# A change to a kernel

A Trainium2 kernel in Tile. Each change is traced through the code before it is run; then its result is given, and at the end why.

## The inputs

From the reference program:

~~~python
kernel_name = 'mk_hybrid_d1_jaxref_r8_591ad9'
~~~

The reference program's inputs, by name, type and shape:

~~~text
L0_attn_a_hidden_states: float32 [8, 512, 128]
L0_attn_a_ln_weight: float32 [128]
L0_attn_a_ln_bias: float32 [128]
L0_attn_a_k_weight: float32 [512, 128]
L0_attn_a_q_weight: float32 [512, 128]
L0_attn_a_bias: float32 [128]
L0_attn_b_w_qkv: float32 [384, 128]
L0_attn_b_w_out: float32 [128, 128]
L0_ffn_gate_w: float32 [128, 8]
L0_ffn_gate_b: float32 [8]
L0_ffn_w1: float32 [8, 128, 512]
L0_ffn_b1: float32 [8, 512]
L0_ffn_w2: float32 [8, 512, 128]
L0_ffn_b2: float32 [8, 128]
L0_ffn_ws1: float32 [128, 512]
L0_ffn_bs1: float32 [512]
L0_ffn_ws2: float32 [512, 128]
L0_ffn_bs2: float32 [128]
~~~

## The kernel

This version passes the check below. Lines that stand in the diff are not repeated here, as marked.

~~~python
import math
from contextlib import ExitStack
import concourse.bass as bass
import concourse.tile as tile
from concourse import mybir
# ... lines 6 to 11 stand in the diff
PSUM = bass.MemoryType.PSUM
P = 128
NB = 8
# ... lines 15 to 21 stand in the diff
E = 8
HID = 512
# ... lines 24 to 29 stand in the diff
@with_exitstack
def model_kernel(
    ctx: ExitStack,
    tc: tile.TileContext,
    hidden: bass.AP,
    ln_w: bass.AP,
    ln_b: bass.AP,
    k_w: bass.AP,
    q_w: bass.AP,
    a_bias: bass.AP,
    w_qkv: bass.AP,
    w_out: bass.AP,
    gate_w: bass.AP,
    gate_b: bass.AP,
    w1: bass.AP,
    b1: bass.AP,
    w2: bass.AP,
    b2: bass.AP,
    ws1: bass.AP,
    bs1: bass.AP,
    ws2: bass.AP,
    bs2: bass.AP,
    out: bass.AP,
):
# ... lines 54 to 60 stand in the diff
    ps_one = ctx.enter_context(tc.tile_pool(name="ps_one", bufs=1, space=PSUM))
    def fixed(shape, name):
        return const.tile(shape, F32, tag=name, name=name)
    x = [fixed([P, T, P], f"x{b}") for b in range(NB)]
    for b in range(NB):
        nc.sync.dma_start(out=x[b], in_=hidden[b].rearrange("(p t) d -> p t d", t=T))
    kw = fixed([P, IC, P], "kw")
    nc.scalar.dma_start(out=kw, in_=k_w.rearrange("(p c) d -> p c d", c=IC))
    lnw_bc = fixed([P, P], "lnw_bc")
    nc.scalar.dma_start(out=lnw_bc, in_=ln_w.partition_broadcast(P))
    lnb_bc = fixed([P, P], "lnb_bc")
    nc.scalar.dma_start(out=lnb_bc, in_=ln_b.partition_broadcast(P))
    qw = fixed([P, IC, P], "qw")
    nc.scalar.dma_start(out=qw, in_=q_w.rearrange("(p c) d -> p c d", c=IC))
    bias_bc = fixed([P, P], "bias_bc")
    nc.scalar.dma_start(out=bias_bc, in_=a_bias.partition_broadcast(P))
    gw_sb = fixed([P, E], "gw_sb")
    nc.scalar.dma_start(out=gw_sb, in_=gate_w)
    gb_bc = fixed([P, E], "gb_bc")
    nc.scalar.dma_start(out=gb_bc, in_=gate_b.partition_broadcast(P))
# ... lines 81 to 96 stand in the diff
    nc.sync.dma_start(out=wout_rows, in_=w_out)
    ident = fixed([P, P], "ident")
    make_identity(nc, ident)
    def constant(value, name):
        t = fixed([P, 1], name)
        nc.gpsimd.memset(t, value)
        return t
    eps1 = constant(LN_EPS, "eps1")
    eps2 = constant(LN2_EPS, "eps2")
    one = constant(1.0, "one")
    alpha = (2.0 / math.pi) ** 1.125
    sq_bias = constant(alpha * math.pi / 4.0, "sq_bias")
    mask = fixed([P, NH, HD], "mask")
    nc.gpsimd.memset(mask, 1.0)
    nc.gpsimd.affine_select(
        out=mask, in_=mask, compare_op=ALU.is_ge, fill=0.0, base=0,
        pattern=[[-HD, NH], [0, HD]], channel_multiplier=1,
    )
    nc.gpsimd.affine_select(
        out=mask, in_=mask, compare_op=ALU.is_ge, fill=0.0, base=HD - 1,
        pattern=[[HD, NH], [0, HD]], channel_multiplier=-1,
    )
# ... lines 119 to 124 stand in the diff
        pt = ps_tr.tile([P, S], F32, tag="tr", name=f"tr_{name}")
        for j, src in enumerate(sources):
            nc.tensor.transpose(pt[:rows, j * P : j * P + n], src, ident[:n, :n])
        copy(dst, pt[:rows, : (len(sources) - 1) * P + n])
    def stats(mv, i0, xb, name):
        st = small.tile([P, T, 6], F32, tag="bnst", name=f"st_{name}")
        for t in range(T):
            nc.vector.bn_stats(st[:, t], xb[:, t])
            nc.vector.bn_aggr(mv[:, i0 + t], st[:, t])
    def inverse_std(mv, n, eps, name):
        std = small.tile([P, NT], F32, tag="std", name=f"std_{name}")
        nc.scalar.activation(std[:, :n], mv[:, :n, 1], AF.Sqrt, bias=eps)
        rstd = small.tile([P, NT], F32, tag="rstd", name=f"rstd_{name}")
        nc.vector.reciprocal(rstd[:, :n], std[:, :n])
        return rstd
    def normalise(dst, xb, mv, rstd, i0):
        for t in range(T):
            i = i0 + t
            nc.vector.tensor_scalar(
                dst[:, t], xb[:, t], mv[:, i, 0:1], rstd[:, i : i + 1],
                op0=ALU.subtract, op1=ALU.mult,
            )
    def inverse_norm(ss, n, name):
        nrm = small.tile([P, NT], F32, tag="std", name=f"nrm_{name}")
        nc.scalar.activation(nrm[:, :n], ss, AF.Sqrt)
        nc.vector.tensor_scalar_max(nrm[:, :n], nrm[:, :n], 1e-12)
# ... lines 151 to 169 stand in the diff
        xpool = c1.enter_context(tc.tile_pool(name="xpool", bufs=1))
        ksq = work.tile([P, IC, P], F32, tag="sq", name="ksq")
        nc.scalar.activation(ksq, kw, AF.Square)
        kss = small.tile([P, IC], F32, tag="kss", name="kss")
        nc.vector.tensor_reduce(kss, ksq, AX.X, ALU.add)
        rk = inverse_norm(kss, IC, "k")
        for c in range(IC):
            nc.vector.tensor_scalar_mul(kw[:, c], kw[:, c], rk[:, c : c + 1])
        kT = fixed([P, IC, P], "kT")
        transposed(
            kT.rearrange("p c i -> p (c i)"), [kw[:, c] for c in range(IC)], "k",
            nc.vector.tensor_copy,
        )
        n = GB * T
        def queries(g):
            q = qpool.tile([P, GB, T, P], F32, tag="q", name=f"q_{g}")
            mv = small.tile([P, n, 2], F32, tag="mv1", name=f"mv1_{g}")
            for j in range(GB):
                stats(mv, j * T, x[g * GB + j], f"a{g}_{j}")
            rstd = inverse_std(mv, n, eps1, f"a{g}")
            mv2 = small.tile([P, n, 2], F32, tag="mv2", name=f"mv2_{g}")
            for j in range(GB):
                mean = mv[:, j * T : (j + 1) * T, 0:1]
                nc.vector.tensor_sub(q[:, j], x[g * GB + j], mean.to_broadcast([P, T, P]))
                nc.vector.tensor_reduce(mean, q[:, j], AX.X, ALU.add)
                nc.vector.tensor_scalar_mul(mean, mean, 1.0 / P)
                normalise(q[:, j], q[:, j], mv, rstd, j * T)
                stats(mv2, j * T, q[:, j], f"a2{g}_{j}")
            rstd2 = inverse_std(mv2, n, eps2, f"a2{g}")
            ss = small.tile([P, n], F32, tag="ss", name=f"ss_{g}")
            for j in range(GB):
                normalise(q[:, j], q[:, j], mv2, rstd2, j * T)
                nc.gpsimd.tensor_mul(
                    q[:, j], q[:, j], lnw_bc[:, None, :].to_broadcast([P, T, P])
                )
                nc.gpsimd.tensor_add(
                    q[:, j], q[:, j], lnb_bc[:, None, :].to_broadcast([P, T, P])
                )
                sq = work.tile([P, T, P], F32, tag="sq", name=f"sq_{g}_{j}")
                nc.scalar.activation(sq, q[:, j], AF.Square)
                nc.vector.tensor_reduce(ss[:, j * T : (j + 1) * T], sq, AX.X, ALU.add)
            rq = inverse_norm(ss, n, f"q{g}")
            for j in range(GB):
                for t in range(T):
                    i = j * T + t
                    nc.vector.tensor_scalar_mul(q[:, j, t], q[:, j, t], rq[:, i : i + 1])
            for j in range(GB):
                b = g * GB + j
                nc.gpsimd.tensor_add(
                    x[b], x[b], bias_bc[:, None, :].to_broadcast([P, T, P])
                )
            return q
        halves = [slice(j * S, (j + 1) * S) for j in range(GB)]
        def scores(g, q):
            u = spool.tile([P, IC, GB * S], F32, tag="u", name=f"u_{g}")
            for j in range(GB):
                qT = work.tile([P, S], F32, tag="qT", name=f"qT_{g}_{j}")
                transposed(qT, [q[:, j, t] for t in range(T)], f"q{g}_{j}", nc.vector.tensor_copy)
                for c in range(IC):
                    s_ps = ps_mm.tile([P, S], F32, tag="mm", name=f"s_{g}_{j}_{c}")
                    nc.tensor.matmul(s_ps, lhsT=kT[:, c], rhs=qT, start=True, stop=True)
                    nc.vector.tensor_scalar(
                        u[:, c, halves[j]], s_ps, -S_MAX, S_MAX, op0=ALU.max, op1=ALU.min
                    )
            return u
        last = []
        def in_turn(*args, **kwargs):
            if not last:
                last.append(nc.scalar.activation(*args, **kwargs))
                return
            with tc.issue_after(last[-1].ins):
                last.append(nc.scalar.activation(*args, **kwargs))
        def weights(g, u):
            v = spool.tile([P, IC, GB * S], F32, tag="v", name=f"v_{g}")
            for h in halves:
                in_turn(v[:, :, h], u[:, :, h], AF.Ln, bias=one, scale=1.0)
            for h in halves:
                in_turn(u[:, :, h], u[:, :, h], AF.Ln, bias=one, scale=-1.0)
                nc.vector.tensor_sub(u[:, :, h], v[:, :, h], u[:, :, h])
            for h in halves:
                in_turn(u[:, :, h], u[:, :, h], AF.Tanh, scale=0.25)
            for h in halves:
                in_turn(u[:, :, h], u[:, :, h], AF.Arctan)
            for h in halves:
                in_turn(v[:, :, h], u[:, :, h], AF.Square, bias=sq_bias, scale=alpha)
                in_turn(v[:, :, h], v[:, :, h], AF.Square)
                in_turn(v[:, :, h], v[:, :, h], AF.Square)
                for c in range(IC):
                    nc.vector.scalar_tensor_tensor(
                        v[:, c, h], in0=u[:, c, h], scalar=math.pi / 4.0, in1=v[:, c, h],
                        op0=ALU.add, op1=ALU.mult,
                    )
            return v
        ss_x = fixed([P, NT], "ss_x")
        xo = []
        def mixed(g, v):
            for j in range(GB):
                b = g * GB + j
                x_ps = ps_y.tile([P, T, P], F32, tag="y", name=f"xps_{b}")
                for t in range(T):
                    for c in range(IC):
                        nc.tensor.matmul(
                            x_ps[:, t],
                            lhsT=v[:, c, j * S + t * P : j * S + (t + 1) * P],
                            rhs=qw[:, c],
                            start=(c == 0),
                            stop=(c == IC - 1),
                        )
                xa = xpool.tile([P, T, P], F32, tag=f"xo{b}", name=f"xo_{b}")
                nc.vector.tensor_copy(xa, x_ps)
                xo.append(xa)
                sq = work.tile([P, T, P], F32, tag="sq", name=f"sqx_{b}")
                nc.scalar.activation(sq, x_ps, AF.Square)
                nc.vector.tensor_reduce(ss_x[:, b * T : (b + 1) * T], sq, AX.X, ALU.add)
        u = scores(0, queries(0))
        for g in range(G):
            q = queries(g + 1) if g + 1 < G else None
            v = weights(g, u)
            u = scores(g + 1, q) if q is not None else None
            mixed(g, v)
        rx = inverse_norm(ss_x, NT, "x")
        for b in range(NB):
            for t in range(T):
                i = b * T + t
                nc.vector.scalar_tensor_tensor(
# ... lines 295 to 303 stand in the diff
        nc.vector.tensor_copy,
# ... lines 305 to 409 stand in the diff
        nc.vector.tensor_scalar_min(neg, src, 0.0)
        nc.scalar.activation(neg, neg, AF.Exp)
# ... lines 412 to 422 stand in the diff
            feature_map(apool, qf, q_ps, f"q_{b}")
            kf = apool.tile([P, T, P], F32, tag="kf", name=f"kf_{b}")
            vv = apool.tile([P, T, P + 1], F32, tag="vv", name=f"vv_{b}")
            nc.gpsimd.memset(vv[:, :, P : P + 1], 1.0)
            for m in range(T // 2):
                kv_ps = ps_mm.tile([P, 2, 2 * P], F32, tag="mm", name=f"kv_ps_{b}_{m}")
                for r in range(2):
                    t = 2 * m + r
                    nc.tensor.matmul(
                        kv_ps[:, r], lhsT=xnT[b][:, t * P : (t + 1) * P],
                        rhs=wqkvT[:, 1:3].rearrange("p j d -> p (j d)"), start=True, stop=True,
                    )
                feature_map(apool, kf[:, 2 * m : 2 * m + 2], kv_ps[:, :, :P], f"k_{b}_{m}")
                nc.scalar.copy(vv[:, 2 * m : 2 * m + 2, :P], kv_ps[:, :, P:])
            m_ps = ps_one.tile([P, P + 1], F32, tag="one", name=f"m_ps_{b}")
            for t in range(T):
                nc.tensor.matmul(
                    m_ps, lhsT=kf[:, t], rhs=vv[:, t], start=(t == 0), stop=(t == T - 1)
                )
            kvx = apool.tile([P, P + NH], F32, tag="kvx", name=f"kvx_{b}")
            nc.vector.tensor_mul(kvx[:, :P], m_ps[:, :P], mask2)
            ksum = small.tile([P, 1], F32, tag="ksum", name=f"ksum_{b}")
            nc.vector.tensor_copy(ksum, m_ps[:, P : P + 1])
            nc.vector.tensor_scalar_mul(kvx[:, P:], mask[:, :, 0], ksum)
            ao = apool.tile([P, T, P], F32, tag="ao", name=f"ao_{b}")
            for m in range(T // 2):
                n_ps = ps_y.tile([P, 2, 2 * P], F32, tag="y", name=f"n_ps_{b}_{m}")
                for r in range(2):
                    t = 2 * m + r
                    nc.tensor.matmul(
                        n_ps[:, r, : P + NH], lhsT=qf[:, t * P : (t + 1) * P], rhs=kvx,
                        start=True, stop=True,
                    )
                den = small.tile([P, 2, NH], F32, tag="den", name=f"den_{b}_{m}")
                nc.vector.tensor_scalar_max(den, n_ps[:, :, P : P + NH], 1e-06)
                nc.vector.reciprocal(den, den)
                for r in range(2):
                    nc.vector.tensor_mul(
                        ao[:, 2 * m + r].rearrange("p (h e) -> p h e", e=HD),
                        n_ps[:, r, :P].rearrange("p (h e) -> p h e", e=HD),
                        den[:, r, :, None].to_broadcast([P, NH, HD]),
                    )
            aoT = apool.tile([P, S], F32, tag="aoT", name=f"aoT_{b}")
            transposed(aoT, [ao[:, t] for t in range(T)], f"ao_{b}", nc.scalar.copy)
            y_ps = ps_y.tile([P, T, P], F32, tag="y", name=f"yc_{b}")
            for t in range(T):
                nc.tensor.matmul(
# ... lines 470 to 478 stand in the diff
    "L0_attn_a_hidden_states",
    "L0_attn_a_ln_weight",
    "L0_attn_a_ln_bias",
    "L0_attn_a_k_weight",
    "L0_attn_a_q_weight",
    "L0_attn_a_bias",
    "L0_attn_b_w_qkv",
    "L0_attn_b_w_out",
    "L0_ffn_gate_w",
    "L0_ffn_gate_b",
    "L0_ffn_w1",
    "L0_ffn_b1",
    "L0_ffn_w2",
    "L0_ffn_b2",
    "L0_ffn_ws1",
    "L0_ffn_bs1",
    "L0_ffn_ws2",
    "L0_ffn_bs2",
]
_OUTS = [((8, 512, 128), "float32")]
def kernel(**inputs):
    import numpy as _np
    import concourse.bacc as _bacc
    import concourse.tile as _tile
    from concourse import mybir as _mybir
    from concourse.bass_utils import run_bass_kernel_spmd as _run
    nc = _bacc.Bacc("TRN2", target_bir_lowering=False, num_devices=1)
    arrays, args = {}, []
    for name in _INS:
        a = _np.ascontiguousarray(inputs[name])
        arrays[f"in_{name}_dram"] = a
        args.append(
            nc.dram_tensor(
                f"in_{name}_dram", a.shape, _mybir.dt.from_np(a.dtype), kind="ExternalInput"
            ).ap()
        )
    for i, (shape, dtype) in enumerate(_OUTS):
        dt = _mybir.dt.from_np(_np.dtype(dtype))
        args.append(nc.dram_tensor(f"out_{i}_dram", shape, dt, kind="ExternalOutput").ap())
    with _tile.TileContext(nc) as tc:
        model_kernel(tc, *args)
    r = _run(nc, [arrays], core_ids=[0])
    return r.results[0]["out_0_dram"]
~~~

## The check

Each version is built for the chip and then run in the instruction-level simulator with its race detector on. The run must end, and the outputs must be finite and agree with the reference within bounds. A version can fail by a data race, a semaphore race, a deadlock, NaN or inf, wrong values, a read of memory that it has not written, or a refusal by the build. The simulator fills memory that was never written with NaN and refuses most reads of bytes that still belong to an earlier tile. Tile gives a tile its slot at its first write; tiles of one tag take their slots in the order in which the code first writes them, while other ready work may be reordered; a deadlock over slots is found when the kernel is built. The race detector takes semaphore waits and drains, with what follows from them, as order. Queue order serves between TensorE's matmuls and transposes, except in the row-tile case below; on another engine it does not order a compute instruction's write after an earlier compute instruction's read, whatever the distance. It also counts as data races, when nothing orders them, two engines on one PSUM bank and 32-partition quadrant, reads included; two matmuls from different row tiles of one tiling mode into one bank and quadrant; and two Pool instructions in which different Q7 cores both read or both write the same 16 partitions, the cores being counted from each operand's start partition. A wait on an engine's compute instruction covers its earlier compute instructions. Most reads of SBUF or PSUM bytes last written under another tensor's name are refused, padding included.

## Change 1, to the kernel above

~~~diff
--- before.py
+++ after.py
@@ -6,6 +6,11 @@
 from concourse.masks import make_identity
 from concourse._compat import with_exitstack
 F32 = mybir.dt.float32
+F32R = mybir.dt.float32r
+BF16 = mybir.dt.bfloat16
+I32 = mybir.dt.int32
+SP = mybir.EngineType.SP
+DRAM = bass.MemoryType.DRAM
 AF = mybir.ActivationFunctionType
 ALU = mybir.AluOpType
 AX = mybir.AxisListType
@@ -15,7 +20,7 @@
 T = 4
 S = P * T
 NT = NB * T
-G = 4
+G = 8
 GB = NB // G
 I = 512
 IC = I // P
@@ -24,6 +29,17 @@
 HC = HID // P
 NH = 16
 HD = P // NH
+TOK = NB * S
+RT = 256
+NTILE = 2 * TOK // RT + E - 1
+REG = TOK + RT
+ROWS = E * REG + (E - 1) * RT
+CX = P + 2
+YROWS = 2 * TOK + 2 * RT
+W_HI, W_LO, W_2 = 0, HID, 2 * HID
+B_2 = W_2 + HID
+B_1 = B_2 + P
+NW = B_1 + HC
 S_MAX = 1.0 - 1e-06
 LN_EPS = 1e-05
 LN2_EPS = 1e-12
@@ -54,7 +70,7 @@
     nc = tc.nc
     const = ctx.enter_context(tc.tile_pool(name="const", bufs=1))
     work = ctx.enter_context(tc.tile_pool(name="work", bufs=2))
-    small = ctx.enter_context(tc.tile_pool(name="small", bufs=4))
+    small = ctx.enter_context(tc.tile_pool(name="small", bufs=2))
     ps_mm = ctx.enter_context(tc.tile_pool(name="ps_mm", bufs=3, space=PSUM))
     ps_y = ctx.enter_context(tc.tile_pool(name="ps_y", bufs=2, space=PSUM))
     ps_tr = ctx.enter_context(tc.tile_pool(name="ps_tr", bufs=2, space=PSUM))
@@ -81,16 +97,34 @@
     b1_rows = fixed([(E + 1) * HC, P], "b1_rows")
     nc.scalar.dma_start(out=b1_rows[: E * HC], in_=b1.rearrange("e (c p) -> (e c) p", p=P))
     nc.scalar.dma_start(out=b1_rows[E * HC :], in_=bs1.rearrange("(c p) -> c p", p=P))
-    b2_sb = fixed([E + 1, P], "b2_sb")
-    nc.scalar.dma_start(out=b2_sb[:E], in_=b2)
-    nc.scalar.dma_start(out=b2_sb[E : E + 1], in_=bs2[None, :])
-    w1_sb = fixed([P, E + 1, HID], "w1_sb")
-    nc.sync.dma_start(out=w1_sb[:, :E], in_=w1.rearrange("e d f -> d e f"))
-    nc.sync.dma_start(out=w1_sb[:, E], in_=ws1)
-    w2_sb = fixed([P, E + 1, HC, P], "w2_sb")
-    for e in range(E):
-        nc.sync.dma_start(out=w2_sb[:, e], in_=w2[e].rearrange("(c p) d -> p c d", p=P))
-    nc.sync.dma_start(out=w2_sb[:, E], in_=ws2.rearrange("(c p) d -> p c d", p=P))
+    wr = fixed([P, E, NW], "wr")
+    bs2_bc = fixed([P, P], "bs2_bc")
+    nc.sync.dma_start(out=bs2_bc, in_=bs2.partition_broadcast(P))
+    ws1_hl = const.tile([P, 2, HID], F32R, tag="ws1_hl", name="ws1_hl")
+    ws2_sb = fixed([P, HC, P], "ws2_sb")
+    nc.sync.dma_start(out=ws2_sb, in_=ws2.rearrange("(c p) d -> p c d", p=P))
+    gw_hl = const.tile([P, 2, E], F32R, tag="gw_hl", name="gw_hl")
+    nc.scalar.copy(gw_hl[:, 0], gw_sb)
+    nc.vector.tensor_sub(gw_hl[:, 1], gw_sb, gw_hl[:, 0].bitcast(F32))
+    with tc.tile_pool(name="stage", bufs=2) as stage:
+        for e in range(E + 1):
+            st = stage.tile([P, HID], F32, tag="w1", name=f"w1_{e}")
+            nc.sync.dma_start(out=st, in_=w1[e] if e < E else ws1)
+            if e < E:
+                hi, lo = wr[:, e, W_HI:W_LO].bitcast(F32R), wr[:, e, W_LO:W_2].bitcast(F32R)
+            else:
+                hi, lo = ws1_hl[:, 0], ws1_hl[:, 1]
+            nc.scalar.copy(hi, st)
+            nc.vector.tensor_sub(lo, st, hi.bitcast(F32))
+            if e < E:
+                nc.sync.dma_start(
+                    out=wr[:, e, W_2:B_2].rearrange("p (c d) -> p c d", c=HC),
+                    in_=w2[e].rearrange("(c p) d -> p c d", p=P),
+                )
+                nc.sync.dma_start(out=wr[:, e, B_2:B_1], in_=b2[e].partition_broadcast(P))
+    nc.gpsimd.tensor_add(
+        wr[:, :, B_2:B_1], wr[:, :, B_2:B_1], bs2_bc[:, None, :].to_broadcast([P, E, P])
+    )
     wqkv_rows = fixed([P, 3, P], "wqkv_rows")
     nc.sync.dma_start(out=wqkv_rows, in_=w_qkv.rearrange("(j p) d -> p j d", p=P))
     wout_rows = fixed([P, P], "wout_rows")
@@ -119,6 +153,66 @@
     rank = fixed([P, E], "rank")
     for e in range(E):
         nc.gpsimd.memset(rank[:, e : e + 1], float(E - e))
+    before = const.tile([P, P], BF16, tag="before", name="before")
+    nc.gpsimd.memset(before, 1.0)
+    nc.gpsimd.affine_select(
+        out=before, in_=before, compare_op=ALU.is_ge, fill=0.0, base=-1,
+        pattern=[[1, P]], channel_multiplier=-1,
+    )
+    ones = const.tile([P, P], BF16, tag="ones", name="ones")
+    nc.gpsimd.memset(ones, 1.0)
+    def numbers(shape, pattern, name, base=0, channel=0):
+        t = fixed(shape, name)
+        nc.gpsimd.iota(
+            t, pattern=pattern, base=base, channel_multiplier=channel,
+            allow_small_or_imprecise_dtypes=True,
+        )
+        return t
+    expert = numbers([P, E], [[1, E]], "expert")
+    region = numbers([P, E], [[REG, E]], "region")
+    limits = numbers([P, TOK // RT], [[RT, TOK // RT]], "limits")
+    tiles = numbers([P, NTILE], [[1, NTILE]], "tiles")
+    tile_row = numbers([P, NTILE], [[RT, NTILE]], "tile_row")
+    token2 = numbers([P, NB, T], [[2 * S, NB], [2, T]], "token2", channel=2 * T)
+    upto = fixed([P, E, E], "upto")
+    nc.gpsimd.memset(upto, 1.0)
+    nc.gpsimd.affine_select(
+        out=upto, in_=upto, compare_op=ALU.is_ge, fill=0.0, base=0,
+        pattern=[[1, E], [-1, E]], channel_multiplier=0,
+    )
+    PR = RT * E // P
+    pad = fixed([P, PR, CX], "pad")
+    nc.gpsimd.memset(pad, 0.0)
+    own = fixed([P, E], "own")
+    nc.gpsimd.memset(own, 1.0)
+    nc.gpsimd.affine_select(
+        out=own, in_=own, compare_op=ALU.is_ge, fill=0.0, base=0,
+        pattern=[[-P // E, E]], channel_multiplier=1,
+    )
+    nc.gpsimd.affine_select(
+        out=own, in_=own, compare_op=ALU.is_ge, fill=0.0, base=P // E - 1,
+        pattern=[[P // E, E]], channel_multiplier=-1,
+    )
+    row0 = numbers([P, 1], [[0, 1]], "row0", channel=PR)
+    shift = fixed([P, E], "shift")
+    nc.vector.tensor_scalar(shift, expert, float(REG - RT), None, op0=ALU.mult)
+    nc.vector.tensor_mul(shift, shift, own)
+    pad0 = fixed([P, 1], "pad0")
+    nc.vector.tensor_reduce(pad0, shift, AX.X, ALU.add)
+    nc.vector.tensor_add(pad0, pad0, row0)
+    in_run = fixed([P, 1], "in_run")
+    nc.vector.tensor_mul(shift, expert, own)
+    nc.vector.tensor_reduce(in_run, shift, AX.X, ALU.add)
+    nc.vector.tensor_scalar(in_run, in_run, float(-2 * RT), float(2 * TOK), op0=ALU.mult, op1=ALU.add)
+    to2 = numbers([P, PR], [[2, PR]], "to2", channel=2 * PR)
+    nc.vector.tensor_scalar(pad[:, :, P], to2, in_run, None, op0=ALU.add)
+    xs = [nc.dram_tensor(f"xs{i}", [ROWS, CX], F32).ap() for i in range(2)]
+    ys = [nc.dram_tensor(f"ys{i}", [YROWS, P], F32).ap() for i in range(2)]
+    for i in range(2):
+        nc.sync.dma_start(
+            out=xs[i][E * REG :].rearrange("(p r) c -> p r c", r=PR),
+            in_=pad[: (E - 1) * RT // PR],
+        )
     def transposed(dst, sources, name, copy):
         rows = sources[0].shape[-1]
         n = sources[0].shape[0]
@@ -151,19 +245,18 @@
         r = small.tile([P, NT], F32, tag="rstd", name=f"rn_{name}")
         nc.vector.reciprocal(r[:, :n], nrm[:, :n])
         return r
-    xnT = [fixed([P, S], f"xnT{b}") for b in range(NB)]
-    def norm_transpose(mv, name):
-        rstd = inverse_std(mv, NT, eps1, name)
-        for b in range(NB):
-            xn = work.tile([P, T, P], F32, tag="xn", name=f"xn_{name}_{b}")
-            normalise(xn, x[b], mv, rstd, b * T)
-            transposed(
-                xnT[b], [xn[:, t] for t in range(T)], f"{name}_{b}",
-                nc.vector.tensor_copy if b % 2 else nc.scalar.copy,
-            )
-    def new_stats(name):
-        return work.tile([P, NT, 2], F32, tag="mv", name=f"mv_{name}")
-    mv_b = new_stats("ffn1")
+    xnT = {}
+    def norm_transpose(b, name):
+        mv = small.tile([P, T, 2], F32, tag="mv4", name=f"mv_{name}_{b}")
+        stats(mv, 0, x[b], f"{name}_{b}")
+        rstd = inverse_std(mv, T, eps1, f"{name}_{b}")
+        xn = work.tile([P, T, P], F32, tag="xn", name=f"xn_{name}_{b}")
+        normalise(xn, x[b], mv, rstd, 0)
+        xnT[b] = work.tile([P, S], F32, tag="xnT", name=f"xnT_{name}_{b}")
+        transposed(
+            xnT[b], [xn[:, t] for t in range(T)], f"{name}_{b}",
+            nc.vector.tensor_copy if b % 2 else nc.scalar.copy,
+        )
     with ExitStack() as c1:
         qpool = c1.enter_context(tc.tile_pool(name="qpool", bufs=G))
         spool = c1.enter_context(tc.tile_pool(name="spool", bufs=2))
@@ -295,9 +388,11 @@
                     x[b][:, t], in0=xo[b][:, t], scalar=rx[:, i : i + 1], in1=x[b][:, t],
                     op0=ALU.mult, op1=ALU.add,
                 )
-            stats(mv_b, b * T, x[b], f"f1_{b}")
     b1T = fixed([P, (E + 1) * HC], "b1T")
     transposed(b1T, [b1_rows], "b1", nc.vector.tensor_copy)
+    nc.vector.tensor_copy(
+        wr[:, :, B_1:], b1T[:, : E * HC].rearrange("p (e c) -> p e c", c=HC)
+    )
     wqkvT = fixed([P, 3, P], "wqkvT")
     transposed(
         wqkvT.rearrange("p j d -> p (j d)"), [wqkv_rows[:, j] for j in range(3)], "wqkv",
@@ -305,105 +400,263 @@
     )
     woutT = fixed([P, P], "woutT")
     transposed(woutT, [wout_rows], "wout", nc.vector.tensor_copy)
+    half = fixed([P, T], "half")
+    nc.gpsimd.memset(half, -0.5)
     @with_exitstack
-    def ffn(fc, mv, name, done):
-        norm_transpose(mv, name)
-        lg_ps = ps_one.tile([P, NT, E], F32, tag="one", name=f"lg_{name}")
-        for b in range(NB):
+    def ffn(fc, layer, name, done):
+        keep = fc.enter_context(tc.tile_pool(name=f"keep_{name}", bufs=1))
+        ring = fc.enter_context(tc.tile_pool(name=f"ring_{name}", bufs=3))
+        hpool = fc.enter_context(tc.tile_pool(name=f"h_{name}", bufs=2))
+        to_experts, to_tokens = f"to_experts_{name}", f"to_tokens_{name}"
+        def scatter(group, dst, rows, src):
+            i = nc.gpsimd.indirect_dma_start(
+                out=dst[:], out_offset=bass.IndirectOffsetOnAxis(ap=rows, axis=0),
+                in_=src, in_offset=None,
+            ).ins
+            tc.declare_no_dep(i, group=group, reason="each row is written once")
+            tc.add_to_no_dep_group(group, i)
+        tops = keep.tile([P, 2, NT], F32, tag="tops", name=f"tops_{name}")
+        count = keep.tile([P, E], BF16, tag="count", name=f"count_{name}")
+        nc.gpsimd.memset(count, 0.0)
+        x_hl = []
+        def dispatch(b):
+            mv = small.tile([P, T, 2], F32, tag="mv4", name=f"mv_{name}_{b}")
+            stats(mv, 0, x[b], f"{name}_{b}")
+            rstd = small.tile([P, T], F32, tag="rstd4", name=f"rstd_{name}_{b}")
+            nc.vector.tensor_scalar_add(rstd, mv[:, :, 1], LN_EPS)
+            nc.gpsimd.tensor_tensor(rstd, rstd, half, op=ALU.pow)
+            xn = ring.tile([P, T, CX], F32, tag="xn", name=f"xn_{name}_{b}")
+            normalise(xn[:, :, :P], x[b], mv, rstd, 0)
+            nc.vector.tensor_copy(xn[:, :, P], token2[:, b])
+            pt = ps_tr.tile([P, S], F32, tag="tr", name=f"tr_{name}_{b}")
             for t in range(T):
-                nc.tensor.matmul(
-                    lg_ps[:, b * T + t], lhsT=xnT[b][:, t * P : (t + 1) * P], rhs=gw_sb,
-                    start=True, stop=True,
-                )
-        full = [P, NT, E]
-        def wide(what):
-            return work.tile(full, F32, tag=what, name=f"{what}_{name}", bufs=1)
-        def narrow(what):
-            return work.tile([P, NT], F32, tag=what, name=f"{what}_{name}", bufs=1)
-        lg = wide("lg")
-        nc.vector.tensor_add(lg, lg_ps, gb_bc[:, None, :].to_broadcast(full))
-        def first_largest(one_hot, top):
-            nc.vector.tensor_reduce(top, lg, AX.X, ALU.max)
-            nc.vector.tensor_tensor(
-                one_hot, lg, top[:, :, None].to_broadcast(full), ALU.is_equal
-            )
-            nc.vector.tensor_mul(one_hot, one_hot, rank[:, None, :].to_broadcast(full))
-            best = small.tile([P, NT], F32, tag="best", name=f"best_{name}")
-            nc.vector.tensor_reduce(best, one_hot, AX.X, ALU.max)
-            nc.vector.tensor_tensor(
-                one_hot, one_hot, best[:, :, None].to_broadcast(full), ALU.is_equal
-            )
-        oh1, top1, oh2, top2 = wide("oh1"), narrow("top1"), wide("oh2"), narrow("top2")
-        first_largest(oh1, top1)
-        nc.vector.scalar_tensor_tensor(
-            lg.rearrange("p n e -> p (n e)"), in0=oh1.rearrange("p n e -> p (n e)"),
-            scalar=-3e38, in1=lg.rearrange("p n e -> p (n e)"), op0=ALU.mult, op1=ALU.add,
-        )
-        first_largest(oh2, top2)
-        nc.vector.tensor_sub(top2, top2, top1)
-        ex, p1 = narrow("ex"), narrow("p1")
-        nc.scalar.activation(ex, top2, AF.Exp)
-        nc.vector.tensor_scalar_add(p1, ex, 1.0)
-        nc.vector.reciprocal(p1, p1)
-        nc.vector.tensor_mul(ex, ex, p1)
-        comb = work.tile([P, NT, E + 1], F32, tag="comb", name=f"comb_{name}", bufs=1)
-        nc.gpsimd.memset(comb[:, :, E : E + 1], 1.0)
-        nc.vector.tensor_mul(oh1, oh1, p1[:, :, None].to_broadcast(full))
-        nc.vector.tensor_mul(oh2, oh2, ex[:, :, None].to_broadcast(full))
-        nc.vector.tensor_add(comb[:, :, :E], oh1, oh2)
-        def hidden_part(b, e):
-            hT = hpool.tile([P, HC, S], F32, tag="hT", name=f"hT_{name}_{b}_{e}")
+                nc.tensor.transpose(pt[:, t * P : (t + 1) * P], xn[:, t, :P], ident)
+            hl = ring.tile([P, 2, S], F32R, tag="hls", name=f"hl_{name}_{b}", bufs=4)
+            nc.scalar.copy(hl[:, 0], pt)
+            nc.vector.tensor_sub(hl[:, 1], pt, hl[:, 0].bitcast(F32))
+            x_hl.append(hl)
+            full = [P, T, E]
+            one = ps_one.tile([P, 3, T, E], F32, tag="one", name=f"one_{name}_{b}")
+            lgr = one[:, :2].rearrange("p a t e -> p (a t e)").rearrange(
+                "p (t n) -> p t n", t=T
+            )
+            for t in range(T):
+                for i in range(2):
+                    nc.tensor.matmul(
+                        lgr[:, t], lhsT=hl[:, i, t * P : (t + 1) * P],
+                        rhs=gw_hl.rearrange("p a e -> p (a e)"), start=(i == 0), stop=(i == 1),
+                    )
+            lg = small.tile(full, F32, tag="lg", name=f"lg_{name}_{b}")
+            nc.vector.tensor_add(lg, lgr[:, :, :E], gb_bc[:, None, :].to_broadcast(full))
+            nc.vector.tensor_add(lg, lg, lgr[:, :, E:])
+            oh = small.tile([P, 2, T, E], F32, tag="oh", name=f"oh_{name}_{b}")
+            def first_largest(k):
+                top = tops[:, k, b * T : (b + 1) * T]
+                nc.vector.tensor_reduce(top, lg, AX.X, ALU.max)
+                nc.vector.tensor_tensor(
+                    oh[:, k], lg, top[:, :, None].to_broadcast(full), ALU.is_equal
+                )
+                nc.vector.tensor_mul(oh[:, k], oh[:, k], rank[:, None, :].to_broadcast(full))
+                best = small.tile([P, T], F32, tag="best", name=f"best_{name}_{b}_{k}")
+                nc.vector.tensor_reduce(best, oh[:, k], AX.X, ALU.max)
+                nc.vector.tensor_tensor(
+                    oh[:, k], oh[:, k], best[:, :, None].to_broadcast(full), ALU.is_equal
+                )
+            first_largest(0)
+            nc.vector.scalar_tensor_tensor(
+                lg, in0=oh[:, 0], scalar=-3e38, in1=lg, op0=ALU.mult, op1=ALU.add,
+            )
+            first_largest(1)
+            both = small.tile(full, BF16, tag="both", name=f"both_{name}_{b}")
+            nc.vector.tensor_add(both, oh[:, 0], oh[:, 1])
+            pre = small.tile(full, BF16, tag="pre", name=f"pre_{name}_{b}")
+            nc.vector.tensor_copy(pre[:, 0], count)
+            for t in range(T - 1):
+                nc.vector.tensor_add(pre[:, t + 1], pre[:, t], both[:, t])
+            nc.vector.tensor_add(count, pre[:, T - 1], both[:, T - 1])
+            place = one[:, 2].rearrange("p t e -> p (t e)")
+            nc.tensor.matmul(
+                place, lhsT=before, rhs=both.rearrange("p t e -> p (t e)"), start=True, stop=False
+            )
+            nc.tensor.matmul(
+                place, lhsT=ones, rhs=pre.rearrange("p t e -> p (t e)"), start=False, stop=True
+            )
+            row = small.tile(full, F32, tag="row", name=f"row_{name}_{b}")
+            nc.vector.tensor_add(row, one[:, 2], region[:, None, :].to_broadcast(full))
+            sel = small.tile([P, 2, T, E], F32, tag="sel", name=f"sel_{name}_{b}")
+            nc.vector.tensor_mul(sel, oh, row[:, None].to_broadcast([P, 2, T, E]))
+            rows = small.tile([P, 2, T], I32, tag="rows", name=f"rows_{name}_{b}")
+            with nc.allow_low_precision(reason="whole numbers, one of them not zero"):
+                nc.vector.tensor_reduce(rows, sel, AX.X, ALU.add)
+            nc.vector.tensor_mul(row, oh[:, 0], expert[:, None, :].to_broadcast(full))
+            nc.vector.tensor_reduce(xn[:, :, P + 1], row, AX.X, ALU.add)
+            for t in range(T):
+                for k in range(2):
+                    scatter(to_experts, xs[layer], rows[:, k, t : t + 1], xn[:, t])
+        def shared(b):
+            hl = x_hl[b]
+            hT = hpool.tile([P, HC, S], F32, tag="hTs", name=f"hTs_{name}_{b}")
             for c in range(HC):
-                h_ps = ps_mm.tile([P, S], F32, tag="mm", name=f"h_{name}_{b}_{e}_{c}")
-                nc.tensor.matmul(
-                    h_ps, lhsT=w1_sb[:, e, c * P : (c + 1) * P], rhs=xnT[b],
-                    start=True, stop=True,
-                )
-                i = e * HC + c
+                h_ps = ps_mm.tile([P, S], F32, tag="mm", name=f"hs_{name}_{b}_{c}")
+                for n, (i, j) in enumerate(((0, 0), (0, 1), (1, 0))):
+                    nc.tensor.matmul(
+                        h_ps, lhsT=ws1_hl[:, i, c * P : (c + 1) * P], rhs=hl[:, j],
+                        start=(n == 0), stop=(n == 2),
+                    )
+                i = E * HC + c
                 nc.scalar.activation(hT[:, c], h_ps, AF.Gelu, bias=b1T[:, i : i + 1])
-            return hT
-        def output_part(b, e, hT):
-            y_ps = ps_y.tile([P, T, P], F32, tag="y", name=f"y_{name}_{b}_{e}")
+            y_ps = ps_y.tile([P, T, P], F32, tag="y", name=f"ysh_{name}_{b}")
             for t in range(T):
                 for c in range(HC):
                     nc.tensor.matmul(
-                        y_ps[:, t], lhsT=hT[:, c, t * P : (t + 1) * P], rhs=w2_sb[:, e, c],
+                        y_ps[:, t], lhsT=hT[:, c, t * P : (t + 1) * P], rhs=ws2_sb[:, c],
                         start=(c == 0), stop=(c == HC - 1),
                     )
-            if e == E:
-                nc.vector.tensor_add(x[b], y_ps, x[b])
-            else:
-                for t in range(T):
+            nc.vector.tensor_add(x[b], y_ps, x[b])
+        def table():
+            def fresh(shape, what, dt=F32):
+                return keep.tile(shape, dt, tag=what, name=f"{what}_{name}")
+            c_ps = ps_one.tile([P, E], F32, tag="one", name=f"c_{name}")
+            nc.tensor.matmul(c_ps, lhsT=ones, rhs=count, start=True, stop=True)
+            cnt = fresh([P, E], "cnt")
+            nc.vector.tensor_copy(cnt, c_ps)
+            pads = fresh([P, E], "pads")
+            nc.vector.tensor_mul(pads, cnt, own)
+            pad1 = fresh([P, 1], "pad1")
+            nc.vector.tensor_reduce(pad1, pads, AX.X, ALU.add)
+            pad_row = fresh([P, 1], "pad_row", I32)
+            nc.vector.tensor_add(pad_row, pad1, pad0)
+            scatter(to_experts, xs[layer], pad_row, pad.rearrange("p r c -> p (r c)"))
+            M = TOK // RT
+            over = fresh([P, E, M], "over")
+            nc.vector.tensor_tensor(
+                over, cnt[:, :, None].to_broadcast([P, E, M]),
+                limits[:, None, :].to_broadcast([P, E, M]), ALU.is_gt,
+            )
+            nt = fresh([P, E], "nt")
+            nc.vector.tensor_reduce(nt, over, AX.X, ALU.add)
+            ends = fresh([P, E, E], "ends")
+            nc.vector.tensor_mul(ends, upto, nt[:, None, :].to_broadcast([P, E, E]))
+            end = fresh([P, E], "end")
+            nc.vector.tensor_reduce(end, ends, AX.X, ALU.add)
+            full = [P, NTILE, E]
+            past = fresh(full, "past")
+            nc.vector.tensor_tensor(
+                past, tiles[:, :, None].to_broadcast(full), end[:, None, :].to_broadcast(full),
+                ALU.is_ge,
+            )
+            of = fresh([P, NTILE], "of")
+            nc.vector.tensor_reduce(of, past, AX.X, ALU.add)
+            nc.vector.tensor_mul(past, past, nt[:, None, :].to_broadcast(full))
+            begin = fresh([P, NTILE], "begin")
+            nc.vector.tensor_reduce(begin, past, AX.X, ALU.add)
+            where = fresh([P, 2, NTILE], "where", I32)
+            nc.vector.tensor_scalar_min(where[:, 0], of, float(E - 1))
+            r = fresh([P, NTILE], "r")
+            nc.vector.scalar_tensor_tensor(
+                r, in0=of, scalar=float(REG), in1=tile_row, op0=ALU.mult, op1=ALU.add
+            )
+            nc.vector.scalar_tensor_tensor(
+                where[:, 1], in0=begin, scalar=float(-RT), in1=r, op0=ALU.mult, op1=ALU.add
+            )
+            return of, where
+        def fetch(i, where):
+            why = "computed on the chip, in range for any counts"
+            e = nc.values_load(
+                where[0:1, 0, i : i + 1], engines=[SP], min_val=0, max_val=E - 1,
+                skip_runtime_bounds_check_because=why,
+            )
+            r = nc.values_load(
+                where[0:1, 1, i : i + 1], engines=[SP], min_val=0, max_val=ROWS - RT,
+                skip_runtime_bounds_check_because=why,
+            )
+            xt = ring.tile([P, 2, CX], F32, tag="xt", name=f"xt_{name}_{i}")
+            nc.sync.dma_start(
+                out=xt, in_=xs[layer][bass.ds(r, RT)].rearrange("(p j) c -> p j c", j=2)
+            )
+            ws = ring.tile([P, NW], F32, tag="ws", name=f"ws_{name}_{i}")
+            nc.sync.dma_start(out=ws, in_=wr[:, bass.ds(e, 1)].rearrange("p a n -> p (a n)"))
+            return xt, ws
+        def hidden_part(i, xt, ws):
+            pt = ps_tr.tile([P, RT], F32, tag="tr", name=f"trt_{name}_{i}")
+            for j in range(2):
+                nc.tensor.transpose(pt[:, j * P : (j + 1) * P], xt[:, j, :P], ident)
+            hl = ring.tile([P, 2, RT], F32R, tag="hl", name=f"hlt_{name}_{i}")
+            nc.scalar.copy(hl[:, 0], pt)
+            nc.vector.tensor_sub(hl[:, 1], pt, hl[:, 0].bitcast(F32))
+            hT = hpool.tile([P, HC, RT], F32, tag="hT", name=f"hT_{name}_{i}")
+            for m in range(HC // 2):
+                h_ps = ps_mm.tile([P, 2, RT], F32, tag="mm", name=f"h_{name}_{i}_{m}")
+                for q in range(2):
+                    c = 2 * m + q
+                    for n, (w, v) in enumerate(((W_HI, 0), (W_HI, 1), (W_LO, 0))):
+                        nc.tensor.matmul(
+                            h_ps[:, q],
+                            lhsT=ws[:, w + c * P : w + (c + 1) * P].bitcast(F32R),
+                            rhs=hl[:, v], start=(n == 0), stop=(n == 2),
+                        )
+                    nc.scalar.activation(
+                        hT[:, c], h_ps[:, q], AF.Gelu, bias=ws[:, B_1 + c : B_1 + c + 1]
+                    )
+            return hT
+        def output_part(i, xt, ws, hT, of):
+            y_ps = ps_y.tile([P, 2, P], F32, tag="y", name=f"y_{name}_{i}")
+            for j in range(2):
+                for c in range(HC):
+                    nc.tensor.matmul(
+                        y_ps[:, j], lhsT=hT[:, c, j * P : (j + 1) * P],
+                        rhs=ws[:, W_2 + c * P : W_2 + (c + 1) * P],
+                        start=(c == 0), stop=(c == HC - 1),
+                    )
+            y = ring.tile([P, 2, P], F32, tag="yo", name=f"yo_{name}_{i}")
+            nc.vector.tensor_add(
+                y, y_ps, ws[:, B_2:B_1].unsqueeze(1).to_broadcast([P, 2, P])
+            )
+            to = ring.tile([P, 2], I32, tag="to", name=f"to_{name}_{i}")
+            nc.vector.scalar_tensor_tensor(
+                to, in0=xt[:, :, P + 1], scalar=of[:, i : i + 1], in1=xt[:, :, P],
+                op0=ALU.not_equal, op1=ALU.add,
+            )
+            for j in range(2):
+                scatter(to_tokens, ys[layer], to[:, j : j + 1], y[:, j])
+        for b in range(NB):
+            dispatch(b)
+            if b >= 2:
+                shared(b - 2)
+        of, where = table()
+        shared(NB - 2)
+        shared(NB - 1)
+        pending = None
+        for i in [*range(NTILE), None]:
+            if i is not None:
+                xt, ws = fetch(i, where)
+                hT = hidden_part(i, xt, ws)
+            if pending:
+                output_part(*pending, of)
+            pending = (i, xt, ws, hT) if i is not None else None
+        p = keep.tile([P, 2, NT], F32, tag="p", name=f"p_{name}")
+        nc.vector.tensor_sub(p[:, 1], tops[:, 1], tops[:, 0])
+        nc.scalar.activation(p[:, 1], p[:, 1], AF.Exp)
+        nc.vector.tensor_scalar_add(p[:, 0], p[:, 1], 1.0)
+        nc.vector.reciprocal(p[:, 0], p[:, 0])
+        nc.vector.tensor_mul(p[:, 1], p[:, 1], p[:, 0])
+        for b in range(NB):
+            y = ring.tile([P, T, 2, P], F32, tag="y2", name=f"y2_{name}_{b}", bufs=2)
+            nc.sync.dma_start(
+                out=y,
+                in_=ys[layer][2 * S * b : 2 * S * (b + 1)].rearrange(
+                    "(p t k) d -> p t k d", t=T, k=2
+                ),
+            )
+            for t in range(T):
+                i = b * T + t
+                for k in range(2):
                     nc.vector.scalar_tensor_tensor(
-                        x[b][:, t], in0=y_ps[:, t], scalar=comb[:, b * T + t, e : e + 1],
-                        in1=x[b][:, t], op0=ALU.mult, op1=ALU.add,
-                    )
-        def biases(b):
-            cT = small.tile([E + 1, S], F32, tag="cT", name=f"cT_{name}_{b}")
-            transposed(
-                cT, [comb[:, b * T + t] for t in range(T)], f"c{name}_{b}", nc.vector.tensor_copy
-            )
-            o_ps = ps_y.tile([P, T, P], F32, tag="y", name=f"o_{name}_{b}")
-            for t in range(T):
-                nc.tensor.matmul(
-                    o_ps[:, t], lhsT=cT[:, t * P : (t + 1) * P], rhs=b2_sb,
-                    start=True, stop=True,
-                )
-            nc.vector.tensor_add(x[b], o_ps, x[b])
-        hpool = fc.enter_context(tc.tile_pool(name=f"h_{name}", bufs=3))
-        pending = None
-        units = [(b, e) for b in range(NB) for e in range(E + 1)]
-        for unit in [*units, None]:
-            hT = hidden_part(*unit) if unit else None
-            if pending:
-                b, e, h = pending
-                output_part(b, e, h)
-                if e == E:
-                    biases(b)
-                    done(b)
-            pending = (*unit, hT) if unit else None
-    mv_c = new_stats("attn_b")
-    ffn(mv_b, "f1", lambda b: stats(mv_c, b * T, x[b], f"c_{b}"))
+                        x[b][:, t], in0=y[:, t, k], scalar=p[:, k, i : i + 1], in1=x[b][:, t],
+                        op0=ALU.mult, op1=ALU.add,
+                    )
+            done(b)
+    ffn(0, "f1", lambda b: None)
     def feature_map(pool, dst, src, name):
         shape = list(src.shape)
         neg = pool.tile(shape, F32, tag=f"neg{name[0]}", name=f"neg_{name}")
@@ -412,11 +665,10 @@
         nc.vector.scalar_tensor_tensor(
             dst, in0=src, scalar=0.0, in1=neg, op0=ALU.max, op1=ALU.add
         )
-    mv_d = new_stats("ffn2")
-    norm_transpose(mv_c, "c")
     mask2 = mask.rearrange("p h e -> p (h e)")
     with tc.tile_pool(name="apool", bufs=2) as apool:
         for b in range(NB):
+            norm_transpose(b, "c")
             q_ps = ps_mm.tile([P, S], F32, tag="mm", name=f"q_ps_{b}")
             nc.tensor.matmul(q_ps, lhsT=wqkvT[:, 0], rhs=xnT[b], start=True, stop=True)
             qf = apool.tile([P, S], F32, tag="qf", name=f"qf_{b}")
@@ -470,9 +722,8 @@
                     y_ps[:, t], lhsT=aoT[:, t * P : (t + 1) * P], rhs=woutT, start=True, stop=True
                 )
             nc.vector.tensor_add(x[b], y_ps, x[b])
-            stats(mv_d, b * T, x[b], f"d_{b}")
     ffn(
-        mv_d, "f2",
+        1, "f2",
         lambda b: nc.sync.dma_start(out=out[b].rearrange("(p t) d -> p t d", t=T), in_=x[b]),
     )
 _INS = [
~~~

### Trace

1. Hunks in order.
- Constants: `F32R`, `BF16`, `I32`; `G` 4→8, so `GB = 1` and `qpool` has 8 slots. TOK 4096, RT 256, NTILE 39, REG 4352, ROWS 36608, CX 130, YROWS 8704, NW 1668.
- `small` goes from 4 to 2 slots per tag.
- Weights: `wr` [128,8,1668], `ws1_hl`, `gw_hl`, pool `stage`; `w1_sb`, `w2_sb`, `b2_sb` go.
- Index constants, `pad`, DRAM `xs`, `ys`, and a pad DMA to the tail of `xs`.
- `norm_transpose` per batch; `xnT` becomes a `work` tag.
- `b1T` is copied into `wr[:, :, B_1:]`; `half` is added.
- `ffn` rewritten: `dispatch`, `shared`, `table`, `fetch`, `hidden_part`, `output_part`, with scatters in no-dependency groups.
- The `mv_*` statistics go.

2. Column layout. `W_2 = 2 * HID` = 1024, `B_2` = 1536, `B_1` = 1664, NW = 1668. HC·P = 512 fills W_2:B_2. Every column has a writer: the copy and subtract, the two DMAs, and the `b1T` copy traced before `ffn`. `bs2_bc` is added to each expert's bias; p0 + p1 = 1, so the shared bias enters once.

3. SBUF per partition.
- `const`: x 16384, kw/qw/kT 6144, wr 53376, ws1_hl 4096, ws2 2048, pad 16·130·4 = 8320, wqkv and wout with transposes 4096, the rest about 5500; about 100 KB.
- `work`: sq, qT, xn, xnT at 2×2048 each, 16 KB. `small` is about 3 KB.
- First phase: qpool 16384, spool 32768, xpool 16384; total about 185 KB.
- FFN: ring xn 6240, hls 16384, xt 3120, ws 20016, hl 6144, yo 3072, y2 8192, about 63 KB; hpool 16384 + 8192; keep about 3 KB; total about 210,000 bytes.
The Trainium skill, SBUF — State Buffer, gives about 208 KiB usable, 212,992 bytes. That is close, so step 4 adds it in bytes.

4. Byte sum, each tile rounded up to 32 B.
- const, large: 16384+6144+53376+4096+2048+8320+4096 = 94464. Eight 512-byte tiles counting mask, lnw, lnb, bias, b1_rows, bs2, ident: that list is seven, 3584. before/ones/upto 768; tiles/tile_row 320; token2, ss_x 256; b1T 160; limits, to2, gw_hl 192; fifteen 32-byte tiles 480. Sum 100224.
- work 16384.
- small ×2: bnst 96, std 128, rstd 128, kss/mv1/mv2/ss/mv4/rstd4/best/rows/ksum 288, lg 128, oh 256, both 64, pre 64, row 128, sel 256, den 128 = 1664 → 3328.
- ring: 6240+16384+3168+20064+6144+3072+96+8192 = 63360.
- hpool 24576.
- keep: tops 256, p 256, over 512, ends 256, past 1248, where 320, of/begin/r 480, small ones 224 = 3552.
Total 211424, which is about 1,400 bytes under about 212,800. It fits narrowly.

5. PSUM. The pools stay at 3+2+2+1 banks. `one` is 96 fp32. `lgr[:, t]` groups close at `stop=(i == 1)` before the next `start`. The `place` matmul with `start=True` clears the bank's bits only; the logits were already read, since `both` depends on `lg`. In `hidden_part` each `h_ps[:, q]` group of three ends before the next begins. ScalarE and VectorE both read `pt`, but the subtract reads `hl[:, 0]` and so follows the copy.

6. Slots at two per tag. `best` is read within each `first_largest`. `rows` of batch b frees after its eight scatters. `hls` has 4 slots: `shared(b-2)` follows `dispatch(b)`, so three are live; `hl` 6 and 7 survive `table()`, which takes none. `xt`, `ws`, `hT` have two live in the pipeline, against 3, 3 and 2 slots. No cycle forms.

7. Places. `before[k,m]` = 1 where m−k−1 ≥ 0, a prefix over partitions. `pre[:, t]` holds a partition's earlier count, at most 32, exact in bf16. Place = earlier batches + earlier t + earlier partitions, unique per expert. The largest row is 7·4352+4095, inside `xs`.

8. Pad rows. PR = 16. For partition p with e = p//16, `pad0` = e·4096 + 16p = e·4352 + 16(p mod 16); adding cnt_e gives 256 rows directly after the tokens, ending at most at 4096+256 = REG. Column P is 2(16p+r) − 512e + 8192, from 8192 to 8702; plus 1 gives at most 8703 < 8704. The tail DMA writes 1792 rows from 112 partitions × 16.

9. Tile table. Σ ceil(cnt/256) lies between 32 and 39. For i ≥ total, `of` = 8 and row = 34816 + 256(i − total) ≤ 36352 = ROWS − RT. Real tiles read only token or pad rows, so no `xs` row is read unwritten. Each token gets rows 2n and 2n+1 of `ys` through `not_equal`, one per chosen expert, and `token2` = 1024b + 8p + 2t matches the `"(p t k)"` read-back.

10. Does `reason="each row is written once"` hold for `to_experts`? Token rows are unique by step 7 and pad rows disjoint by step 8; it holds.

11. Does it hold for `to_tokens`? The pad destination subtracts `in_run`, so every expert's pad rows point at the same rows 8192..8703. A pad row has column P+1 = 0. Pad row q of expert e goes to 8192 + 2q + (e ≠ 0). Take experts 1 and 2, each with cnt not a multiple of 256: the last tile of each contains pad row 0, and both write `ys` row 8193. Every surplus tile (`of` = 8) writes all odd rows 8193..8703 again. With eight data-dependent counts, two of experts 1..7 having a remainder is close to certain.

12. Are those writes ordered? They come from different `scatter` calls, or from the same j in different tiles, and `tc.declare_no_dep(i, group=group, ...)` removes the edge between them. Slot reuse gives partial order: `y` of tile i waits for the scatters of tile i−3 (`yo`, 3 slots), so writes three or more tiles apart are ordered. Experts average about 1024 tokens, four or five tiles, so last tiles are often three or more apart. The last tile of expert 7 and the first surplus tile are adjacent, as are consecutive surplus tiles. Surplus exists whenever total < 39; with remainders averaging half a tile, total is near 36, giving about three surplus tiles writing identical rows. The Trainium skill, DMA: Bandwidth & Descriptors, states that DMAs through one queue are not ordered and only the completion semaphore orders them. No such wait lies between tiles i and i+1: an unordered write-write on `ys[0]`. Whether the detector exempts declared pairs, the Trainium skill does not say.

13. Remaining places. Reads of `ys` rows below 8192 and of `xs` in `fetch` are outside the groups and keep their dependencies. `allow_low_precision` wraps only the `rows` reduce; the bf16 adds are elementwise. `pow` on GpSimd takes SBUF operands only. On fp32-DMA'd `ws` read as float32r, and on integer scatter of 16 rows per index, the Trainium skill does not say; a build refusal stays possible.

14. Weighing. Space fits by about 1.4 KB, indices stay in range, slots close. The printed fault is the repeated, unordered writes of `ys` rows 8192..8703 from adjacent tiles under a false no-dependency claim. It harms no value, since those rows are never read, but it should be reported as a data race. A refusal at build would come earlier but rests on nothing printed.

Verdict before the run: it fails with a data race (chance of passing: 33 in 100).

### Result

The version failed with a data race.

~~~text
RaceCondition: Single-core race (core 0)
WRITE(ys0) without proper synchronization with prior op WRITE(ys0) that updates DMASW7_49 to 272, but this WRITE only waited on DMASW7_49 >= 256. Both are SDMA packets (numbered per (queue, engine) ring, over the whole run, in the order their producers registered them): prior is packet #135 on SWDGE queue 0 (qPoolDynamic) engine 6; current is packet #137 on SWDGE queue 0 (qPoolDynamic) engine 0: different SDMA engines of one queue, and nothing but a waited semaphore orders packets across engines. Remedy: wait the earlier DMA's semaphore before issuing the later one, or keep every packet of one [cut]
Prior Instruction I-4315 :  PL DMACopy wait:S[DVE_49]>=897 out=[dt.float32@ys0_set:[[128, 8704], [1, 128]]] in=[dt.float32@yo_f1_35_4309_set:[[256, 128], [1, 128]], dt.int32@to_f1_35_4311_set:[[2, 128], [1, 1]], R[Pool_last_index_4313]] queue=qPoolDynamic mode=Copy oob_is_err=True cce_op=AluOpType.bypass single_packet=False ant_dge_precooked=False  update:S[DMASW7_49]+=16
Current Instruction I-4369 :  PL DMACopy wait:S[DVE_49]>=900 out=[dt.float32@ys0_set:[[128, 8704], [1, 128]]] in=[dt.float32@yo_f1_36_4363_set:[[256, 128], [1, 128]], dt.int32@to_f1_36_4365_set:[[2, 128], [1, 1]], R[Pool_last_index_4367]] queue=qPoolDynamic mode=Copy oob_is_err=True cce_op=AluOpType.bypass single_packet=False ant_dge_precooked=False  update:S[DMASW1_49]+=16
~~~

## Trying a fix

Steps 11 and 12 found this. Tiles 35 and 36, I-4315 and I-4369, both write odd spare rows of ys0; the second waits for DMASW7_49 >= 256, not 272. The remedy text is cut. Every expert pad row and every tail row needs its own destination, in both layers.

~~~diff
--- before.py
+++ after.py
@@ -36,5 +36,5 @@
 ROWS = E * REG + (E - 1) * RT
 CX = P + 2
-YROWS = 2 * TOK + 2 * RT
+YROWS = 2 * TOK + 2 * (2 * E - 1) * RT
 W_HI, W_LO, W_2 = 0, HID, 2 * HID
 B_2 = W_2 + HID
@@ -201,10 +201,6 @@
     nc.vector.tensor_reduce(pad0, shift, AX.X, ALU.add)
     nc.vector.tensor_add(pad0, pad0, row0)
-    in_run = fixed([P, 1], "in_run")
-    nc.vector.tensor_mul(shift, expert, own)
-    nc.vector.tensor_reduce(in_run, shift, AX.X, ALU.add)
-    nc.vector.tensor_scalar(in_run, in_run, float(-2 * RT), float(2 * TOK), op0=ALU.mult, op1=ALU.add)
-    to2 = numbers([P, PR], [[2, PR]], "to2", channel=2 * PR)
-    nc.vector.tensor_scalar(pad[:, :, P], to2, in_run, None, op0=ALU.add)
+    to2 = numbers([P, PR], [[2, PR]], "to2", base=2 * TOK, channel=2 * PR)
+    nc.vector.tensor_scalar(pad[:, :, P], to2, float(2 * E * RT), None, op0=ALU.add)
     xs = [nc.dram_tensor(f"xs{i}", [ROWS, CX], F32).ap() for i in range(2)]
     ys = [nc.dram_tensor(f"ys{i}", [YROWS, P], F32).ap() for i in range(2)]
@@ -214,4 +210,5 @@
             in_=pad[: (E - 1) * RT // PR],
         )
+    nc.vector.tensor_copy(pad[:, :, P], to2)
     def transposed(dst, sources, name, copy):
         rows = sources[0].shape[-1]
~~~

Expert pads now use pairs from 8192 to 12287, and tail rows pairs from 12288 to 15871, the last row of the enlarged `ys`. Each pad or tail row is fetched at most once per layer, so no destination repeats. The copy into `pad` must wait for both tail DMAs, an ordinary tracked dependency. SBUF use falls slightly. The remaining risk is a later fault in the combine or in layer two, which the first run may not have reached. Chance of passing: 84 in 100.

The patched version passed the check.

The run confirms that the shared destinations were the whole fault under this check, in both layers; it was not run on a chip. The patch cures it: no destination repeats, at the price of 7168 more DRAM rows in each `ys`. "needs its own destination" asks for more than the order requires: tiles three or more apart are already ordered by `yo`'s slots, and expert 0's even rows meet no odd one. The scatters and their group are kept.

## Why change 1 failed

The deciding rule is that a no-dependency declaration removes the wait but supplies no order. The Trainium skill, DMA: Bandwidth & Descriptors, and the message agree that across SDMA engines only a waited semaphore orders the packets of two DMAs. Before the change, expert outputs were added into `x[b]` in SBUF by VectorE, with no scatter.

By the code only the checker objects, since the read-back ends at row 8191; not run on a chip.

The trace in hindsight. The forecast was right. Step 11 found the shared pad destinations and step 12 decided the case by showing no wait between adjacent tiles. One wording in step 11 is wrong: the code adds `in_run` (`op0=ALU.add`), which itself holds 8192 − 512·e, as the formula of step 8 has it. The total "near 36" was a guess from average counts; the tiles that the message names fit it. The sum of step 4 recounts to 211,424 bytes, on an assumed 32-byte rounding.

The runs settle three doubts. The detector does not exempt pairs declared free of dependence. The build accepts the float32r reads of `ws` and the 16-row scatter left open in step 13. The space fits.

To carry over. When scatters are declared free of dependence because each row is written once, compute the destination of padding and surplus rows too, and check that no two DMAs of the group without a wait between them share one, even in a region that is never read.
